# A change to a kernel

A Trainium2 kernel in raw Bass. Each change is traced through the code before it is run; then its result is given, and at the end why.

## The kernel

This version passes the check below. Parts that the changes do not touch are left out, as marked.

~~~python
from contextlib import ExitStack
import numpy as np
import concourse.bass as bass
from concourse import mybir
from concourse.alu_op_type import AluOpType as ALU
F32 = mybir.dt.float32
BF16 = mybir.dt.bfloat16
I32 = mybir.dt.int32
ACT = mybir.ActivationFunctionType
AX = mybir.AxisListType.X
P = 128
WIN = 32
GT = 4
PR = 2
GP = GT // PR
NG = 4
# ... lines 17 to 22 left out
def gnn_program(nc, x, src, dst, etype, eweight, W0, b0, W1, b1, W2, b2, Wih, Whh, bih, bhh, out):
    N, D = x.shape
    E = src.shape[0]
    T = W1.shape[0]
    KEYS = WIN * T
# ... lines 28 to 31 left out
    NBLK = 4
    PB = NT // PR // NBLK
    NCOL = NT + UT
    NW = -(-N // WIN)
    NPAD = NW * WIN
    LASTB = NPAD - WIN
# ... lines 38 to 40 left out
    assert D == P and KEYS == P and NCH * CW == N and CW <= P
    h0_tab = nc.dram_tensor("h0_tab", [N, D], F32).ap()
    p_tab = nc.dram_tensor("p_tab", [N, T * D], F32).ap()
    q_tab = nc.dram_tensor("q_tab", [NPAD, T * D], F32).ap()
# ... lines 45 to 48 left out
    q_rows = q_tab.rearrange("n (t d) -> (n t) d", t=T)
    with ExitStack() as ctx:
        def sb(name, shape, dt=F32):
            return ctx.enter_context(nc.sbuf_tensor(name, shape, dt))
# ... lines 53 to 77 left out
        top = sb("top", [PB, NBLK])
        low = sb("low", [PB, NBLK])
        bad = sb("bad", [PB, 5, NBLK])
# ... lines 81 to 84 left out
        nought = sb("nought", [P, 1])
# ... lines 86 to 88 left out
        iota = sb("iota", [P, KEYS])
# ... lines 90 to 101 left out
        hot = sb("hot", [P, NG, GT, KEYS])
# ... lines 103 to 106 left out
        qwin = sb("qwin", [P, NG, GP, D])
        nodehot = sb("nodehot", [P, NG, GT, WIN])
        nodew = sb("nodew", [P, NG, GT, WIN])
# ... lines 110 to 112 left out
        mv2 = sb("mv2", [P, 2, 2])
        sd2 = sb("sd2", [P, 2, 1])
        sd = sb("sd", [P, 1])
        rs = sb("rs", [P, 1])
        st = sb("st", [P, 3, T * D])
        h1b = sb("h1b", [P, 2, CW])
        h1s = h1b[:, 0, :]
        g_more = sb("g_more", [P, 2, GT, D])
        x1s = st[0:CW, 0, 2 * P:3 * P]
        w_raw = qwin[:, :, :, :].rearrange("p a b d -> p (a b) d")[:, 0:7, :]
        zrows = rows[:, 0, :, :].rearrange("p t d -> p (t d)")
        xstats = rows[0:CW, 1, :, :].rearrange("p t d -> p (t d)")[:, 0:NCH * 6].rearrange("p (c k) -> p c k", k=6)
        shift0, var0, sd0, rs0 = (rows[0:CW, 1, :, :].rearrange("p t d -> p (t d)")[:, (6 + i) * NCH:(7 + i) * NCH]
                                  for i in range(4))
        LIN = NCH * D
        x_rows = accs[0:CW, 0:LIN].rearrange("p (c d) -> p c d", d=D)
        TG = [(c, min(4, NCH - c)) for c in range(0, NCH, 4)]
        hot_rows = hot[:, :, :, :].rearrange("p a b k -> p a (b k)")
        def table_rows(k):
            m = accs[0:CW, LIN + k * 4 * D:LIN + (k + 1) * 4 * D] if k < len(TG) - 1 else G[0:CW, 0, :, :].rearrange("p t d -> p (t d)")
            return m[:, 0:TG[k][1] * D].rearrange("p (c d) -> p c d", d=D)
        x_lin = x.rearrange("(p c) d -> p c d", p=CW)
        h0_lin = h0_tab.rearrange("(p c) d -> p c d", p=CW)
        x_mod = x.rearrange("(c p) d -> p c d", p=CW)
        HALVES = (slice(0, 112), slice(112, CW))
        cntb = sb("cntb", [T + 1, 2, CW])
        g_cnt = cntb[:, 0, :]
        NGRP = NT // GT
        R0, R1 = 11, 12
        FW = D + T
        HR = 8
        NOCT = NT // (NBLK * PR)
        GO = NGRP // NOCT
        F0 = LIN
        assert NOCT == PB and F0 + R0 * GT * FW <= A0 and F0 + (len(TG) - 1) * 4 * D <= A0 and HR * GT * CW <= LIN
        from_t = nodehot[0:CW, :, :, :].rearrange("p a b n -> p (a b n)")[:, 0:NOCT]
        next_t = nodehot[0:CW, :, :, :].rearrange("p a b n -> p (a b n)")[:, NOCT:2 * NOCT]
        def slot0(k):
            return accs[:, F0 + k * GT * FW:F0 + (k + 1) * GT * FW].rearrange("p (t f) -> p t f", f=FW)
        def ones_of(k):
            return accs[:, k * GT * CW:(k + 1) * GT * CW].rearrange("p (t n) -> p t n", n=CW)
        def slot1(k):
            if k < NG:
                return G[:, k]
            if k < 2 * NG:
                return edge0[:, (k - NG) * GT * D:(k - NG + 1) * GT * D].rearrange("p (t d) -> p t d", d=D)
            if k < 2 * NG + 2:
                return g_more[:, k - 2 * NG]
            whole = (nodehot, nodew)[k - 2 * NG - 2][:, :, :, :].rearrange("p a b n -> p (a b n)")
            return whole.rearrange("p (t d) -> p t d", d=D)
        stf = st[:, :, :].rearrange("p a b -> p (a b)")
        gru = stf[:, 0:5 * CW].rearrange("p (a b) -> p a b", a=5)
        o_st = stf[:, 2 * T * D:2 * T * D + D]
        pb = [ctx.enter_context(nc.psum_tensor(f"bank{i}", [P, 512], F32)) for i in range(8)]
        s = {n: sem("s_" + n) for n in (
            "dst_in src_in typ_in w_in w0_in w0_set bias_in wload w12_in pads const qpad zero wT sets "
            "step scan flagsum oct rows_out masks prep baseout basein "
            "rel_go pstep floats rel_in keys_in preT preC wrap x_again "
            "stats0 sqrt0 norm0_a norm0_d norm0_p zeroed xs_pad tab tab_t tab_c tab_m tab_e "
            "idx0 dv0 hot0 out0 acc0 "
# ... lines 173 to 179 stand in the diff
        s_g1 = [sem(f"s_gather1_{q}") for q in range(R1)]
        s_ld = [sem(f"s_ld{q}") for q in range(2)]
        s_q = [sem(f"s_qwin{q}") for q in range(NG)]
        class Steps:
            def __init__(self, key, names, ahead=1):
                self.sem, self.names, self.m, self.ahead = s[key], names.split(), len(names.split()), ahead
            def start(self, eng):
                eng.sem_inc(self.sem, self.ahead * self.m)
            def at(self, name, c, back=0):
                return c * self.m + ((self.ahead - back) * self.m + self.names.index(name) + 1)
            def wait(self, eng, name, c, back=0):
                eng.wait_ge(self.sem, self.at(name, c, back))
            def done(self, ins):
                ins.then_inc(self.sem, 1)
        MD = Steps("mid_d", "x1 stats mean eps inv twice half rstd h q")
        MA = Steps("mid_a", "sums cnt x1 sqrt hT p zero")
        MP = Steps("mid_p", "agg hT p q")
        UD = Steps("upd_d", "rh pre diff zdiff new out")
        UA = Steps("upd_a", "agg r z n")
        UP = Steps("upd_p", "agg gates outT")
        RING = NG
        def apart(eng):
            eng.nop(nofuse=True)
        OCT = NBLK * PR * P
        n_full = E // OCT
        n_tail = E % OCT
        LR = 96
        assert 0 < n_tail and n_full == PB - 1 and LR < n_full
        def bcast(ap, n):
            return ap.unsqueeze(2).to_broadcast([ap.shape[0], ap.shape[1], n])
        def mid(ap, n):
            return ap.unsqueeze(1).to_broadcast([ap.shape[0], n, ap.shape[1]])
        def load_edges(eng, ap, to, pads, ev):
            flat = to.rearrange("p g e -> p (g e)")
            eng.dma_start(flat[0:LR, :], ap[0:LR * OCT].rearrange("(p e) -> p e", e=OCT)).then_inc(s[ev], 16)
            eng.wait_ge(s["pads"], pads)
            eng.dma_start(flat[LR:n_full, :], ap[LR * OCT:n_full * OCT].rearrange("(p e) -> p e", e=OCT)).then_inc(s[ev], 16)
            eng.dma_start(flat[n_full:PB, 0:n_tail], ap[E - n_tail:E].rearrange("(a e) -> a e", a=1)).then_inc(s[ev], 16)
        EDGES_IN = 3 * 16
        EDGE_BANK = (4, 6, 4, 6, 4, 6)
        iota_p = pb[1][:, 0:P]
        SUM_BANK = (0, 2, 3, 6)
        WLOADS = 4 * 16
        W12_IN = 4 * 16
        def sp_prologue(eng):
            load_edges(eng, dst, dst_i, 1, "dst_in")
            for i, (a, b) in enumerate(PIECES):
                if i == 1:
                    load_edges(eng, src, src_i, 2, "src_in")
                for h in HALVES:
                    eng.dma_start(x_rows[h, a:b, :], x_lin[h, a:b, :]).then_inc(s_x[i], 16)
            load_edges(eng, etype, typ_i, 3, "typ_in")
            load_edges(eng, eweight, w_a, 4, "w_in")
            for a, b in PIECES:
                for h in HALVES:
                    eng.dma_start(xs[h, a:b, 0:D], x_mod[h, a:b, :]).then_inc(s["x_again"], 16)
            for to, ap in ((w1a, W1[:, 0:D, :].rearrange("t f g -> f t g")), (w1b, W1[:, D:2 * D, :].rearrange("t f g -> f t g")),
                           (w2, W2.rearrange("t f g -> f t g"))):
                eng.dma_start(to[:, :, :], ap).then_inc(s["w12_in"], 16)
            eng.dma_start(b2s[:, :], b2).then_inc(s["w12_in"], 16)
# ... lines 240 to 249 left out
        def act_prologue(eng):
            eng.dma_start(w_raw[:, 0, :], W0).then_inc(s["w0_in"], 16)
            eng.dma_start(b0bc[:, :], b0.rearrange("(a d) -> a d", a=1).to_broadcast([P, D])).then_inc(s["bias_in"], 16)
            eng.dma_start(b1r[:, :], b1.rearrange("(a t) d -> a (t d)", a=1).to_broadcast([P, T * D])).then_inc(s["bias_in"], 16)
# ... lines 254 to 261 left out
        def act_w0(eng):
            eng.wait_ge(s["w0_in"], 17)
            eng.activation(w0t[:, :], pb[2][:, 0:D], ACT.Copy).then_inc(s["w0_set"], 1)
        def act_weights(eng):
            eng.wait_ge(s["wT"], 1)
            eng.activation(wih[:, :, :].rearrange("p k d -> p (k d)"), pb[0][:, 0:3 * D], ACT.Copy)
            eng.activation(whh[:, :, :].rearrange("p k d -> p (k d)"), pb[3][:, 0:3 * D], ACT.Copy)
            eng.activation(bg[:, :], pb[3][:, 384:390], ACT.Copy).then_inc(s["sets"], 1)
# ... lines 270 to 276 left out
        def act_float(eng, k, a, a_i):
            eng.wait_ge(s[k], EDGES_IN)
            eng.activation(a, a_i, ACT.Copy).then_inc(s["floats"], 1)
# ... lines 280 to 283 left out
        def act_edges(eng, arrays):
            for n in arrays:
# ... lines 286 to 290 left out
                for k in range(2):
                    ins = eng.activation(
                        to[:, 0:NT].rearrange("e (p k) -> e k p", k=2 * HK)[:, k * HK:(k + 1) * HK, :],
                        pb[b + k][:, 0:half].rearrange("e (k p) -> e k p", k=HK), ACT.Copy)
                ins.then_inc(s["preC"], 1)
        def act_wrap(eng, to, copied):
            eng.wait_ge(s["preC"], copied)
            eng.activation(to[:, NT:], to[:, 0:UT], ACT.Copy).then_inc(s["wrap"], 1)
# ... lines 299 to 336 left out
                eng.transpose(pb[0][:, k * D:(k + 1) * D], w_raw[:, 1 + k, :], ident[:, :])
            for k in range(3):
                eng.transpose(pb[3][:, k * D:(k + 1) * D], w_raw[:, 4 + k, :], ident[:, :])
            eng.transpose(pb[3][:, 384:390], bg_raw, ident[0:6, 0:6]).then_inc(s["wT"], 1)
        def pe_edges(eng, arrays):
            eng.wait_ge(s["prep"], 1)
            for n, (a, k, v) in list(enumerate(((src_a, "floats", 1), (typ_a, "floats", 2), (rel_a, "rel_in", 1),
                                           (w_a, "w_in", EDGES_IN), (src4_a, "keys_in", 1), (key_a, "keys_in", 2))))[arrays]:
                eng.wait_ge(s[k], v)
                if n == 0:
                    eng.wait_ge(s["masks"], 1)
                if n >= 2:
                    eng.wait_ge(s["preC"], n - 1)
                b = EDGE_BANK[n]
                for k in range(NBLK * PR):
                    c = k * PB % (NT // 2)
                    ins = eng.transpose(pb[b + 2 * k // (NBLK * PR)][:, c:c + PB],
                                        a[:, k // PR, k % PR * P:(k % PR + 1) * P], ident[0:PB, 0:PB])
                ins.then_inc(s["preT"], 1)
        def pool_prologue(eng):
            eng.memset(ones[:, :], 1.0).then_inc(s["const"], 1)
            eng.wait_ge(s["const"], 1)
            eng.affine_select(out=ident[:, :], in_=ones[:, :], compare_op=ALU.is_equal, fill=0.0, base=0,
                              pattern=[[-1, P]], channel_multiplier=1).then_inc(s["const"], 1)
            eng.iota(iota[:, :], [[1, KEYS]], base=0, channel_multiplier=0,
                     allow_small_or_imprecise_dtypes=True).then_inc(s["const"], 1)
            eng.iota(part[:, :], [[0, 1]], base=0, channel_multiplier=1, allow_small_or_imprecise_dtypes=True)
            eng.iota(tile_no[:, :], [[PR, NBLK]], base=0, channel_multiplier=PR * NBLK,
                     allow_small_or_imprecise_dtypes=True).then_inc(s["const"], 1)
            eng.memset(nought[:, :], 0.0)
            eng.memset(tiny[:, 0:1], 1.0).then_inc(s["const"], 1)
            eng.memset(zrows, 0.0).then_inc(s["qpad"], 1)
        def pool_edges(eng):
            eng.memset(xs[:, :, D:D + T], 0.0)
            eng.memset(xs[:, NCH, 0:D], 0.0).then_inc(s["xs_pad"], 1)
        in_order = [0]
        def seq(eng, ins):
            in_order[0] += 1
            ins.then_inc(s["step"], 1)
            eng.wait_ge(s["step"], in_order[0])
        def dve_pads(eng):
            eng.memset(dst_i[LR:PB, :, :], int(FAR)).then_inc(s["pads"], 1)
            eng.memset(src_i[LR:PB, :, :], 0).then_inc(s["pads"], 1)
            eng.memset(typ_i[LR:PB, :, :], 0).then_inc(s["pads"], 1)
            eng.memset(w_a[LR:PB, :, :], 0.0).then_inc(s["pads"], 1)
        def dve_scan(eng):
            eng.wait_ge(s["const"], 4)
            eng.wait_ge(s["dst_in"], EDGES_IN)
            eng.tensor_scalar(cap_a, dst_i, float(N - 1), None, ALU.min)
            eng.tensor_reduce(low[:, :], dst_i, AX, ALU.min)
            eng.tensor_copy(oct_f[:, 0:1], dst_i[:, 0, 0:1])
            eng.tensor_scalar(late[:, :], tile_no[:, :], CW / UT, -float(CW * (LAG - 1)) + 0.25, ALU.mult, ALU.add)
            seq(eng, eng.tensor_scalar(base_f[:, :], dst_i[:, :, 0], float(LASTB), None, ALU.min))
            eng.tensor_reduce(top[:, :], cap_a, AX, ALU.max)
            eng.tensor_scalar(oct_f[:, 1:2], oct_f[:, 0:1], 1.0 / CW, 0.5 / CW - 0.5, ALU.mult, ALU.add)
            seq(eng, eng.tensor_scalar(late[:, :], late[:, :], float(LASTB), None, ALU.min))
            eng.tensor_tensor(bad[:, 0, :], base_f[:, :], late[:, :], ALU.is_lt)
            eng.tensor_tensor(bad[:, 1, :], low[:, :], base_f[:, :], ALU.is_lt)
            eng.tensor_scalar(bad[:, 3, :], top[:, :], oct_f[:, 0:1], float(CW) - 0.5, ALU.subtract, ALU.is_gt)
            eng.tensor_scalar(bad[:, 4, :], low[:, :], oct_f[:, 0:1], None, ALU.is_lt)
# ... lines 397 to 403 stand in the diff
            seq(eng, eng.tensor_tensor(oct_f[:, 3:4], oct_f[:, 0:1], oct_f[:, 2:3], ALU.subtract))
            eng.tensor_scalar(oct_d[:, :], ident[0:PB, 0:PB], oct_f[:, 3:4], None, ALU.mult).then_inc(s["oct"], 1)
        def dve_flag(eng):
            eng.wait_ge(s["flagsum"], 1)
            seq(eng, eng.tensor_scalar(badp[:, 0:1], pb[4][:, 0:1], 0.5, None, ALU.is_gt))
            eng.tensor_copy(flag_i[:, :], badp[0:1, 0:1]).then_inc(s["prep"], 1)
            eng.tensor_scalar(badp[:, 1:2], badp[:, 0:1], -1.0, 1.0, ALU.mult, ALU.add).then_inc(s["prep"], 1)
            eng.wait_ge(s["prep"], 2)
            eng.tensor_scalar(base_f[:, :], base_f[:, :], badp[0:PB, 1:2], None, ALU.mult).then_inc(s["prep"], 1)
            seq(eng, eng.tensor_scalar(oct_f[:, 1:3], oct_f[:, 1:3], badp[0:PB, 1:2], None, ALU.mult))
            eng.tensor_copy(base_i[:, NBLK:NBLK + 1], oct_f[:, 1:2]).then_inc(s["prep"], 1)
            eng.wait_ge(s["prep"], 3)
            eng.tensor_copy(base_i[:, 0:NBLK], base_f[:, :]).then_inc(s["prep"], 1)
            eng.tensor_scalar(oct_f[:, 3:4], badp[0:PB, 1:2], float(CW), None, ALU.mult).then_inc(s["rel_go"], 1)
        def dve_masks(eng):
            eng.wait_ge(s["rows_out"], 1)
            eng.tensor_scalar(from_t, pb[5][0:CW, 0:PB], part[0:CW, :], None, ALU.is_le)
            eng.tensor_scalar(next_t, pb[5][0:CW, 0:PB], part[0:CW, :], None, ALU.is_gt).then_inc(s["masks"], 1)
        pool_order = [0]
        def pool_seq(eng, ins):
            pool_order[0] += 1
            ins.then_inc(s["pstep"], 1)
            eng.wait_ge(s["pstep"], pool_order[0])
        def pool_rel(eng):
            eng.wait_ge(s["rel_go"], 1)
            dst_o, rel_o, key_o = (a.rearrange("p g e -> p (g e)") for a in (dst_i, rel_a, key_a))
            pool_seq(eng, eng.tensor_scalar(rel_o, dst_o, oct_f[:, 2:3], None, ALU.subtract))
            pool_seq(eng, eng.tensor_scalar(key_o, rel_o, float(CW) - 0.5, oct_f[:, 3:4], ALU.is_gt, ALU.mult))
            eng.tensor_tensor(rel_o, rel_o, key_o, ALU.subtract).then_inc(s["rel_in"], 1)
        def dve_keys(eng):
            eng.wait_ge(s["rel_in"], 1)
            eng.wait_ge(s["floats"], 2)
            eng.scalar_tensor_tensor(src4_a, src_a, float(T), typ_a, ALU.mult, ALU.add).then_inc(s["keys_in"], 1)
            seq(eng, eng.tensor_tensor(cap_a, dst_i, bcast(base_f[:, :], PR * P), ALU.subtract))
            eng.scalar_tensor_tensor(key_a, cap_a, float(T), typ_a, ALU.mult, ALU.add).then_inc(s["keys_in"], 1)
        def dve_gate_bias(eng):
            eng.wait_ge(s["sets"], 1)
            eng.tensor_tensor(brz[:, :], bg[:, 0:2], bg[:, 3:5], ALU.add)
        def ln_dve(eng, S, A, c, src_rows, to):
            var, sq, r = mv[0:CW, 1:2], sd[0:CW, :], rs[0:CW, :]
            apart(eng)
            S.done(eng.bn_stats(stats[0:CW, 0, :], src_rows))
            S.wait(eng, "stats", c)
            apart(eng)
            S.done(eng.bn_aggr(mv[0:CW, :], stats[0:CW, 0, :]))
            S.wait(eng, "mean", c)
            S.done(eng.tensor_scalar(var, var, EPS, None, ALU.add))
            A.wait(eng, "sqrt", c)
            S.done(eng.reciprocal(r, sq))
            S.wait(eng, "inv", c)
            S.done(eng.scalar_tensor_tensor(sq, r, var, sq, ALU.mult, ALU.add))
            S.wait(eng, "twice", c)
            S.done(eng.reciprocal(r, sq))
            S.wait(eng, "half", c)
            S.done(eng.tensor_scalar(r, r, 2.0, None, ALU.mult))
            S.wait(eng, "rstd", c)
            S.done(eng.tensor_scalar(to, src_rows, mv[0:CW, 0:1], r, ALU.subtract, ALU.mult))
        def ln_act(eng, S, D_, c):
            D_.wait(eng, "eps", c)
            S.done(eng.activation(sd[0:CW, :], mv[0:CW, 1:2], ACT.Sqrt))
# ... lines 464 to 467 left out
        def dve_stats(eng, b):
# ... lines 469 to 471 left out
            seq(eng, ins)
        def dve_variance(eng, b):
# ... lines 474 to 478 left out
            seq(eng, eng.tensor_tensor(r, mean_e, mean_o, ALU.subtract))
            seq(eng, eng.scalar_tensor_tensor(r, r, 0.25, r, ALU.mult, ALU.mult))
            seq(eng, eng.scalar_tensor_tensor(va, va, 1.0 / D, r, ALU.mult, ALU.add))
            eng.tensor_scalar(va, va, EPS, None, ALU.add).then_inc(s["stats0"], 1)
        def dve_scales(eng, b):
# ... lines 484 to 486 left out
            seq(eng, eng.reciprocal(r, q))
            seq(eng, eng.tensor_tensor(r, r, va, ALU.mult))
            seq(eng, eng.tensor_tensor(q, r, q, ALU.add))
            seq(eng, eng.reciprocal(r, q))
# ... lines 491 to 522 left out
        def layer(eng, step, chunk, sweep_start=None, sweep_end=None):
# ... lines 524 to 549 left out
        def pairs_in(eng, key, g, back=0, p=0):
            eng.wait_ge(s[key], g.pair + (RING * GP - back * GP + p))
        def bases(eng, pair, many, top=LASTB):
            _, v = nc.values_load_multi_w_load_instructions(
                base_row[0:1, pair:pair + many], engines=[eng.engine], min_val=0, max_val=top,
# ... lines 555 to 558 left out
        def next_rownos(eng, layer_no, table, ev, g):
            eng.tensor_copy(rowno[:, layer_no, g.slot * GT:(g.slot + 1) * GT],
                            table[:, bass.ds(g.col + UT, GT)]).then_inc(s[ev], 1)
        def sums_in(eng, key, pairs):
            eng.wait_ge(s[key], pairs + RING * GP)
        def l0_pool(eng):
# ... lines 565 to 573 left out
            def step(j, n, q, w, left):
# ... lines 575 to 577 left out
                for t in range(GT):
                    k = g.slot * GT + t
                    eng.indirect_dma_start(G[:, g.slot, t, :], None, h0_tab,
                                           bass.IndirectOffsetOnAxis(rowno[:, 0, k:k + 1], 0)).then_inc(s_g0[g.slot], 16)
            layer(eng, step, lambda c, pairs, k: None, sweep_end=sweep_end)
        def l0_dve(eng):
# ... lines 584 to 590 left out
            def hots(g):
                cols = bass.ds(g.col, GT)
# ... lines 593 to 595 left out
                eng.tensor_tensor(nodehot[:, g.slot], mid(iota[:, 0:WIN], GT), bcast(rel_t[:, cols], WIN),
                                  ALU.is_equal).then_inc(s["dv0"], 1)
                eng.wait_ge(s["dv0"], g.gi + 1)
                eng.tensor_tensor(nodew[:, g.slot], nodehot[:, g.slot], bcast(w_t[:, cols], WIN),
                                  ALU.mult).then_inc(s["hot0"], 1)
            AHEAD = 2
            def step(j, n, q, w, left):
# ... lines 603 to 608 left out
                for p in range(GP):
                    b = w * WIN
                    pairs_in(eng, "acc0", g, p=p)
                    a = acc0[:, bass.ds(b, WIN)]
                    eng.tensor_tensor(a, o[:, p * WIN:(p + 1) * WIN], a, ALU.add)
                    a = cnt[:, bass.ds(b, WIN)]
                    eng.tensor_tensor(a, o[0:T + 1, 256 + p * WIN:256 + (p + 1) * WIN], a, ALU.add).then_inc(s["acc0"], 1)
# ... lines 616 to 618 left out
            def sweep_end(w):
                eng.wait_ge(s["hot0"], (w + 1) * (NB * NG) + RING)
                eng.tensor_scalar(rel_t[:, :], rel_t[:, :], float(-WIN), None, ALU.add).then_inc(s["shift"], 1)
                eng.wait_ge(s["shift"], w + 1)
            def chunk(c, pairs, k):
                xc = xs[0:CW, bass.ds(c, 1), 0:D].rearrange("p a d -> p (a d)")
# ... lines 625 to 637 left out
        def l0_act(eng):
            h0_stored(eng)
            eng.wait_ge(s["preT"], 6)
            eng.activation(accs[:, A0:], nought[:, :].to_broadcast([P, NPAD * T - A0]), ACT.Copy).then_inc(s["zeroed"], 1)
            MA.start(eng)
            def chunk(c, pairs, k):
                cols = bass.ds(c * CW, CW)
                if k == 0:
# ... lines 646 to 648 left out
                    MA.done(eng.activation(st[:, 0, 0:CW], acc0[:, cols], ACT.Copy))
                    MA.done(eng.activation(g_cnt[:, :], cnt[:, cols], ACT.Copy))
                if k == 1:
                    MD.wait(eng, "x1", c)
                    MA.done(eng.activation(xs[0:CW, bass.ds(c, 1), 0:D].rearrange("p a d -> p (a d)"), x1s, ACT.Copy))
# ... lines 654 to 658 left out
                if k == 2:
                    MP.wait(eng, "p", c)
                    eng.wait_ge(s["st_p"], c * 16 + 16)
                    MA.done(eng.activation(st[0:CW, 1, :], pb[7][0:CW, :], ACT.Copy))
                if k == 3:
                    eng.activation(acc0[:, cols], nought[:, :].to_broadcast([P, CW]), ACT.Copy)
                    MA.done(eng.activation(cnt[:, cols], nought[0:T + 1, :].to_broadcast([T + 1, CW]), ACT.Copy))
            layer(eng, lambda *a: None, chunk)
        def l0_pe(eng):
# ... lines 668 to 672 left out
            def step(j, n, q, w, left):
# ... lines 674 to 678 left out
                for t in range(GT):
                    p = t // PR
                    eng.matmul(o[:, p * WIN:(p + 1) * WIN], G[:, g.slot, t, :], nodew[:, g.slot, t, :],
                               start=t % PR == 0, stop=t % PR == PR - 1)
                for t in range(GT):
                    p = t // PR
                    ins = eng.matmul(o[0:T + 1, 256 + p * WIN:256 + (p + 1) * WIN], typew[:, g.slot, t, :],
# ... lines 686 to 707 left out
        def l0_sp(eng):
            def store(kind, to, ap):
                eng.dma_start(to, ap).then_inc(s["st_" + kind], 16)
            def chunk(c, pairs, k):
                if k == 0:
                    MA.wait(eng, "cnt", c)
                    store("c", c_tab[bass.ds(c * T, T), :], g_cnt[0:T, :])
                if k == 1:
                    MA.wait(eng, "hT", c)
                    store("h", h_tab[bass.ds(c * P, P), :], h1s[:, :])
                if k == 2:
                    MA.wait(eng, "p", c)
                    store("p", p_tab[bass.ds(c * CW, CW), :], st[0:CW, 1, :])
                if k == 3:
                    MD.wait(eng, "q", c)
                    store("q", q_tab[bass.ds(c * CW, CW), :], st[0:CW, 2, :])
            layer(eng, lambda *a: None, chunk)
        ALL_STORED = 16 + 16 * NCH
        def l1_pool(eng):
# ... lines 727 to 736 left out
            def step(j, n, q, w, left):
# ... lines 738 to 741 left out
                for t in range(GT):
                    k = g.slot * GT + t
                    eng.indirect_dma_start(G[:, g.slot, t, :], None, p_rows,
                                           bass.IndirectOffsetOnAxis(rowno[:, 1, k:k + 1], 0)).then_inc(s_g1[g.slot], 16)
            layer(eng, step, lambda c, pairs, k: None, sweep_end=sweep_end)
        def l1_sp(eng):
            for k in ("st_p", "st_q", "st_h", "st_c"):
                eng.wait_ge(s[k], ALL_STORED)
            def chunk(c, pairs, k):
                if k == 0:
                    UD.wait(eng, "diff", c, 1)
                    eng.dma_start(h1s[:, :], h_tab[bass.ds(c * P, P), :]).then_inc(s["upd_ld"], 16)
                    eng.dma_start(g_cnt[0:T, :], c_tab[bass.ds(c * T, T), :]).then_inc(s["upd_ld"], 16)
                if k == NG - 1:
                    UD.wait(eng, "out", c)
                    eng.dma_start(out[bass.ds(c * CW, CW), :], o_st[0:CW, :]).then_inc(s["upd_st"], 16)
            AHEAD = NG // 2
            def windows(g, w):
                eng.wait_ge(*grp("exp1", g, NG))
                for p in range(GP):
                    b = w * WIN
                    eng.dma_start(qwin[:, g.slot, p, :], q_rows[bass.ds(b * T, KEYS), :]).then_inc(s_q[g.slot], 16)
# ... lines 764 to 771 left out
        def l1_dve(eng):
# ... lines 773 to 781 left out
            def hots(g):
                eng.wait_ge(*grp("out1", g, NG))
                eng.tensor_tensor(hot[:, g.slot], mid(iota[:, :], GT), bcast(key_t[:, bass.ds(g.col, GT)], KEYS),
# ... lines 785 to 792 left out
            def step(j, n, q, w, left):
# ... lines 794 to 799 left out
                for p in range(GP):
                    pairs_in(eng, "acc1", g, p=p)
                    a = accs[:, bass.ds(w * WIN * T, KEYS)]
                    eng.tensor_tensor(a, pb[4 + g.two][:, p * KEYS:(p + 1) * KEYS], a, ALU.add).then_inc(s["acc1"], 1)
# ... lines 804 to 807 left out
            def sweep_end(w):
                eng.wait_ge(s["hot1"], (w + 1) * (NB * NG) + RING)
                eng.tensor_scalar(key_t[:, :], key_t[:, :], float(-KEYS), None, ALU.add).then_inc(s["shift"], 1)
                eng.wait_ge(s["shift"], w + (1 + NW))
                eng.wait_ge(s["swept1"], w + 1)
            def chunk(c, pairs, k):
# ... lines 814 to 819 left out
                if k == 2:
# ... lines 821 to 828 left out
                    UD.done(eng.tensor_tensor(o_st[0:CW, :], pb[7][0:CW, 256:256 + D],
                                              xs[0:CW, bass.ds(c, 1), 0:D].rearrange("p a d -> p (a d)"), ALU.add))
            layer(eng, step, chunk, sweep_start, sweep_end)
        def l1_act(eng):
# ... lines 833 to 836 left out
            def hot_copy(g):
                eng.wait_ge(*grp("tr1", g))
                eng.wait_ge(*grp("exp1", g, 2))
                eng.activation(hotT[:, g.two, :], pb[g.two][:, :], ACT.Copy).then_inc(s["tc1"], 1)
# ... lines 841 to 853 left out
            def chunk(c, pairs, k):
                if k == 0:
                    UP.wait(eng, "agg", c)
                    UP.wait(eng, "gates", c, 1)
                    UA.done(eng.activation(gru[:, 0, :], pb[6][:, 0:CW], ACT.Copy))
# ... lines 859 to 868 left out
        def l1_pe(eng):
# ... lines 870 to 882 left out
            def expand(g):
                eng.wait_ge(*grp("tc1", g))
                eng.wait_ge(s_q[g.slot], g.loaded)
                eng.wait_ge(*grp("sum1", g, 2))
                for t in range(GT):
                    ins = eng.matmul(pb[2 + g.two][:, t * D:(t + 1) * D], hotT[:, g.two, t * P:(t + 1) * P],
                                     qwin[:, g.slot, t // PR, :], start=True, stop=True)
                ins.then_inc(s["exp1"], 1)
            def sums(g):
                eng.wait_ge(*grp("relu1", g))
                pairs_in(eng, "acc1", g, back=1)
                for t in range(GT):
                    p = t // PR
                    ins = eng.matmul(pb[4 + g.two][:, p * KEYS:(p + 1) * KEYS], rows[:, g.two, t, :], hot[:, g.slot, t, :],
# ... lines 897 to 909 left out
            def chunk(c, pairs, k):
                agg, h = gru[:, 0, :], h1s[:, :]
                if k == 0:
# ... lines 913 to 915 left out
                    keys = accs[:, bass.ds(c * (CW * T), CW * T)].rearrange("p (n t) -> p t n", t=T)
# ... lines 917 to 942 left out
        def f0_pool(eng):
# ... lines 944 to 946 left out
            for g in range(NGRP):
                if g >= R0:
                    eng.wait_ge(s["out0"], g - R0 + 1)
                for t in range(GT):
                    k = g * GT + t
                    eng.indirect_dma_start(slot0(g % R0)[:, t, 0:D], None, h0_tab,
                                           bass.IndirectOffsetOnAxis(src_t[:, k:k + 1], 0)).then_inc(s_g0[g % R0], 16)
        D_STATS, A_ROOT, D_NRM, P_TURN, A_HID, P_P, P_Q, A_P, D_Q = 1, 1, 6, 7, 7, 12, 13, 12, 15
        SEEN0, WEIGHED0 = 6, 4
        def f0_dve(eng):
# ... lines 957 to 959 left out
            eng.tensor_copy(iota_p, iota[:, :]).then_inc(s["iota_set"], 1)
            eng.wait_ge(s["iota_set"], 1)
# ... lines 962 to 969 left out
            def variance(c):
                xc, mean_var, var = xs[0:CW, c, 0:D], mv2[0:CW, c % 2, :], mv2[0:CW, c % 2, 1:2]
                eng.wait_ge(s["acc0"], ready(c) // GO)
                if c >= 2:
                    eng.wait_ge(s["c_nrm"], c - 1)
                seq(eng, eng.bn_stats(stats[0:CW, 0, :], xc))
                seq(eng, eng.bn_aggr(mean_var, stats[0:CW, 0, :]))
                eng.tensor_scalar(var, var, EPS, None, ALU.add).then_inc(s["c_var"], 1)
            def normalize(c):
                xc, sq, r = xs[0:CW, c, 0:D], sd2[0:CW, c % 2, :], rs[0:CW, :]
                mean, var = mv2[0:CW, c % 2, 0:1], mv2[0:CW, c % 2, 1:2]
                eng.wait_ge(s["c_var"], c + 1)
                eng.wait_ge(s["c_sqrt"], c + 1)
                if c:
                    eng.wait_ge(s["c_nrm"], c)
                seq(eng, eng.reciprocal(r, sq))
                seq(eng, eng.scalar_tensor_tensor(sq, r, var, sq, ALU.mult, ALU.add))
                seq(eng, eng.reciprocal(r, sq))
                if c:
                    eng.wait_ge(s["c_hT"], c)
                eng.tensor_scalar(st[0:CW, 0, P:2 * P], xc, mean, r, ALU.subtract, ALU.mult).then_inc(s["c_nrm"], 1)
            def q_out(c):
                eng.wait_ge(s["c_q"], c + 1)
                eng.wait_ge(s["st_q"], c * 16 + 16)
                eng.tensor_tensor(st[0:CW, 2, :], pb[5][0:CW, :], b1r[0:CW, :], ALU.add).then_inc(s["c_qe"], 1)
            def gather_sums(o, b):
                eng.wait_ge(s["out0"], (o + 1) * GO)
                if o:
                    eng.wait_ge(s["acc0"], o)
                else:
                    eng.wait_ge(s["x_again"], X_AGAIN)
                got = pb[SUM_BANK[o % 4]][0:CW, 0:FW]
                for n, m in ((0, from_t), (1, next_t)):
                    a = xs[0:CW, bass.ds(b + n, 1), :].rearrange("p a f -> p (a f)")
                    ins = eng.scalar_tensor_tensor(a, got, m[:, o:o + 1], a, ALU.mult, ALU.add)
                ins.then_inc(s["acc0"], 1)
            for g in range(-SEEN0, STEPS0):
                if g + SEEN0 < NGRP:
                    hots(g + SEEN0)
                o = (g - GO) // GO
                if (g - GO) % GO == 0 and 0 <= o < NOCT:
                    if o % 4 == 0:
                        first = bases(eng, NT // PR + o, 4, NCH - 1)
                    gather_sums(o, first[o % 4])
                if (c := chunk_at(g, D_NRM)) is not None:
                    normalize(c)
                if (c := chunk_at(g, D_STATS)) is not None:
                    variance(c)
                if (c := chunk_at(g, D_Q)) is not None:
                    q_out(c)
        def f0_act(eng):
            h0_stored(eng)
            eng.wait_ge(s["preT"], 6)
            ZW = -(-(NPAD * T - A0) // NCH)
            def zero(ap):
                eng.activation(ap, nought[0:ap.shape[0], :].to_broadcast([ap.shape[0], ap.shape[1]]), ACT.Copy).then_inc(s["zeroed"], 1)
            def weigh(g):
                G0 = slot0(g % R0)
                eng.wait_ge(s_g0[g % R0], 16 * GT * (g // R0 + 1))
                for t in range(GT):
                    ins = eng.activation(G0[:, t, 0:D], G0[:, t, 0:D], ACT.Copy, scale=w_t[:, g * GT + t:g * GT + t + 1])
                ins.then_inc(s["dv0"], 1)
            def root(c):
                eng.wait_ge(s["c_var"], c + 1)
                if c >= 2:
                    eng.wait_ge(s["c_nrm"], c - 1)
                eng.activation(sd2[0:CW, c % 2, :], mv2[0:CW, c % 2, 1:2], ACT.Sqrt).then_inc(s["c_sqrt"], 1)
            def hidden(c):
                eng.wait_ge(s["c_hT"], c + 1)
                if c >= 2:
                    eng.wait_ge(s["c_q"], c - 1)
                eng.wait_ge(s["st_h"], max(c, 1) * 16)
                eng.wait_ge(s["st_c"], max(c, 1) * 16)
                eng.activation(h1b[:, c % 2, :], pb[4][:, 0:CW], ACT.Relu, scale=2.0)
                eng.activation(cntb[0:T, c % 2, :], pb[4][0:T, 128:128 + CW], ACT.Copy).then_inc(s["c_h1"], 1)
            def p_out(c):
                eng.wait_ge(s["c_p"], c + 1)
                eng.wait_ge(s["st_p"], c * 16 + 16)
                eng.activation(st[0:CW, 1, :], pb[7][0:CW, :], ACT.Copy).then_inc(s["c_pe"], 1)
# ... lines 1049 to 1054 stand in the diff
                if (c := chunk_at(g, A_HID)) is not None:
                    hidden(c)
                if (c := chunk_at(g, A_ROOT)) is not None:
                    root(c)
                if (c := chunk_at(g, A_P)) is not None:
                    p_out(c)
                    clear(c)
                if g == 0:
                    zero(accs[:, HR * GT * CW:LIN])
                    zero(accs[:, F0 + R0 * GT * FW:A0])
            eng.wait_ge(s["out0"], NGRP)
            zero(accs[:, 0:HR * GT * CW])
            for k in range(R0):
                zero(accs[:, F0 + k * GT * FW:F0 + (k + 1) * GT * FW])
        def f0_pe(eng):
            eng.wait_ge(s["preC"], 6)
            eng.wait_ge(s["sets"], 1)
            eng.wait_ge(s["w12_in"], W12_IN)
            def group(g):
                eng.wait_ge(s["hot0"], g + 1)
                eng.wait_ge(s["dv0"], g + 1)
                o = g // GO
                if g % GO == 0 and o >= 4:
                    eng.wait_ge(s["acc0"], o - 3)
                for t in range(GT):
                    n = g % GO * GT + t
                    ins = eng.matmul(pb[SUM_BANK[o % 4]][0:CW, 0:FW], ones_of(g % HR)[:, t, :], slot0(g % R0)[:, t, :],
                                     start=n == 0, stop=n == GO * GT - 1)
                ins.then_inc(s["out0"], 1)
            def turned(c):
                eng.wait_ge(s["c_nrm"], c + 1)
                if c:
                    eng.wait_ge(s["c_h1"], c)
                eng.transpose(pb[4][:, 0:CW], st[0:CW, 0, P:2 * P], ident[0:CW, 0:CW])
                eng.transpose(pb[4][0:T, 128:128 + CW], xs[0:CW, c, D:FW], ident[0:CW, 0:CW]).then_inc(s["c_hT"], 1)
            def p_rows_of(c):
                eng.wait_ge(s["c_h1"], c + 1)
                if c:
                    eng.wait_ge(s["c_pe"], c)
                eng.matmul(pb[7][0:CW, :], h1b[:, c % 2, :], w1a[:, :, :].rearrange("f t g -> f (t g)"),
                           start=True, stop=True).then_inc(s["c_p"], 1)
            def q_rows_of(c):
                eng.wait_ge(s["c_h1"], c + 1)
                if c:
                    eng.wait_ge(s["c_qe"], c)
                eng.matmul(pb[5][0:CW, :], h1b[:, c % 2, :], w1b[:, :, :].rearrange("f t g -> f (t g)"),
                           start=True, stop=True).then_inc(s["c_q"], 1)
            for g in range(STEPS0):
                if g < NGRP:
                    group(g)
                if (c := chunk_at(g, P_TURN)) is not None:
                    turned(c)
                if (c := chunk_at(g, P_P)) is not None:
                    p_rows_of(c)
                if (c := chunk_at(g, P_Q)) is not None:
                    q_rows_of(c)
        def f0_sp(eng):
            for c in range(NCH):
                eng.wait_ge(s["c_h1"], c + 1)
                eng.wait_ge(s["st_c"], c * 16 + 16)
                eng.wait_ge(s["st_h"], c * 16 + 16)
                eng.dma_start(c_tab[c * T:(c + 1) * T, :], cntb[0:T, c % 2, :]).then_inc(s["st_c"], 16)
                eng.dma_start(h_tab[c * P:(c + 1) * P, :], h1b[:, c % 2, :]).then_inc(s["st_h"], 16)
                eng.wait_ge(s["c_pe"], c + 1)
                for h in (HALVES if c == NCH - 1 else (slice(0, CW),)):
                    eng.dma_start(p_tab[c * CW + h.start:c * CW + h.stop, :], st[h, 1, :]).then_inc(s["st_p"], 16)
                eng.wait_ge(s["c_qe"], c + 1)
                eng.dma_start(q_tab[c * CW:(c + 1) * CW, :], st[0:CW, 2, :]).then_inc(s["st_q"], 16)
        def f1_pool(eng):
            eng.wait_ge(s["out0"], NGRP)
            eng.wait_ge(s["preC"], 5)
            eng.wait_ge(s["st_p"], ALL_STORED + 16)
            for g in range(NGRP):
                if g >= R1:
                    eng.wait_ge(s["sum1"], g - R1 + 1)
                for t in range(GT):
                    k = g * GT + t
                    eng.indirect_dma_start(slot1(g % R1)[:, t, :], None, p_rows,
                                           bass.IndirectOffsetOnAxis(src4_t[:, k:k + 1], 0)).then_inc(s_g1[g % R1], 16)
# ... lines 1134 to 1145 stand in the diff
                eng.dma_start(h1b[:, c % 2, :], h_tab[c * P:(c + 1) * P, :]).then_inc(s_ld[c % 2], 16)
                eng.dma_start(cntb[0:T, c % 2, :], c_tab[c * T:(c + 1) * T, :]).then_inc(s_ld[c % 2], 16)
            def finished(c):
                eng.wait_ge(s["u_add"], c + 1)
                eng.dma_start(out[c * CW:(c + 1) * CW, :], o_st[0:CW, :]).then_inc(s["upd_st"], 16)
            for g in range(-2, STEPS1):
                if g + 2 < NGRP:
                    if g % 2 == 0:
                        base = bases(eng, (g + 2) * GP, 2 * GP)
                    windows(g + 2, base)
                if (c := chunk_at(g, -2)) is not None:
                    node_rows(c)
                if (c := chunk_at(g, 5)) is not None:
                    finished(c)
            eng.wait_ge(s["upd_st"], 16 * NCH + 16)
        def f1_dve(eng):
            h0_stored(eng)
            dve_gate_bias(eng)
            def hots(g):
                if g >= NG:
                    eng.wait_ge(s["out1"], g - NG + 1)
                eng.tensor_tensor(hot[:, g % NG], mid(iota_p, GT), bcast(key_t[:, g * GT:(g + 1) * GT], KEYS),
                                  ALU.is_equal).then_inc(s["hot1"], 1)
            def total(g):
                eng.wait_ge(s["exp1"], g + 1)
                eng.wait_ge(s_g1[g % R1], 16 * GT * (g // R1 + 1))
                if g >= 2:
                    eng.wait_ge(s["out1"], g - 1)
                eng.tensor_tensor(rows[:, g % 2], pb[2 + g % 2][:, :].rearrange("p (t d) -> p t d", d=D), slot1(g % R1),
                                  ALU.add).then_inc(s["sum1"], 1)
            d, n_, z, r = gru[:, 4, :], gru[:, 3, :], gru[:, 2, :], gru[:, 1, :]
            def candidate(c):
                eng.wait_ge(s["u_rz"], c + 1)
                if c:
                    eng.wait_ge(s["u_out"], c)
                seq(eng, eng.scalar_tensor_tensor(d, pb[7][:, 128:128 + CW], bg[:, 5:6], r, ALU.add, ALU.mult))
                eng.tensor_tensor(d, pb[7][:, 0:CW], d, ALU.add).then_inc(s["u_pre"], 1)
            def blend(c):
                eng.wait_ge(s["u_tanh"], c + 1)
                seq(eng, eng.tensor_tensor(d, h1b[:, c % 2, :], n_, ALU.subtract))
                seq(eng, eng.tensor_tensor(d, d, z, ALU.mult))
                eng.tensor_tensor(d, d, n_, ALU.add).then_inc(s["u_new"], 1)
            def add_x(c):
                eng.wait_ge(s["u_out"], c + 1)
                eng.wait_ge(s["upd_st"], c * 16 + 16)
                eng.tensor_tensor(o_st[0:CW, :], pb[7][0:CW, 256:256 + D], xs[0:CW, c, 0:D], ALU.add).then_inc(s["u_add"], 1)
            for g in range(-3, STEPS1):
                if g + 3 < NGRP:
                    hots(g + 3)
                if 0 <= g + 1 < NGRP:
                    total(g + 1)
                if (c := chunk_at(g, 4)) is not None:
                    add_x(c)
                if (c := chunk_at(g, 2)) is not None:
                    candidate(c)
                if (c := chunk_at(g, 3)) is not None:
                    blend(c)
                if 0 <= g < NGRP:
                    if g == 0:
                        eng.wait_ge(s["zeroed"], R0 + 3)
                        eng.wait_ge(s["c_zero"], NCH)
# ... lines 1207 to 1209 left out
                    for p in range(GP):
                        if g or p:
                            eng.wait_ge(s["acc1"], g * GP + p)
                        a = accs[:, bass.ds(base[g % NG * GP + p] * T, KEYS)]
                        eng.tensor_tensor(a, pb[4 + g % 2][:, p * KEYS:(p + 1) * KEYS], a, ALU.add).then_inc(s["acc1"], 1)
        def f1_act(eng):
            eng.activation(tiny[:, 1:2], tiny[:, 0:1], ACT.Sigmoid)
            def hot_copy(g):
# ... lines 1218 to 1220 left out
                eng.activation(hotT[:, g % 2, :], pb[0][:, :], ACT.Copy).then_inc(s["tc1"], 1)
# ... lines 1222 to 1224 left out
            def agg_copy(c):
# ... lines 1226 to 1228 left out
                eng.activation(gru[:, 0, :], pb[6][:, 0:CW], ACT.Copy).then_inc(s["u_aggc"], 1)
# ... lines 1230 to 1251 left out
        def f1_pe(eng):
            eng.wait_ge(s["acc0"], NOCT)
            for k in ("c_h1", "c_pe", "c_qe"):
# ... lines 1255 to 1262 left out
            def expand(g):
                eng.wait_ge(s["tc1"], g + 1)
                eng.wait_ge(s_q[g % NG], 16 * GP * (g // NG + 1))
                if g >= 2:
                    eng.wait_ge(s["sum1"], g - 1)
                for t in range(GT):
                    ins = eng.matmul(pb[2 + g % 2][:, t * D:(t + 1) * D], hotT[:, g % 2, t * P:(t + 1) * P],
                                     qwin[:, g % NG, t // PR, :], start=True, stop=True)
                ins.then_inc(s["exp1"], 1)
            def sums(g):
# ... lines 1273 to 1275 left out
                for t in range(GT):
                    p = t // PR
                    ins = eng.matmul(pb[4 + g % 2][:, p * KEYS:(p + 1) * KEYS], rows[:, g % 2, t, :], hot[:, g % NG, t, :],
# ... lines 1279 to 1399 left out
def kernel(**inputs):
# ... lines 1401 to 1404 left out
    for name in _INS:
        a = np.ascontiguousarray(inputs[name])
        arrays[f"in_{name}_dram"] = a
        args.append(nc.dram_tensor(f"in_{name}_dram", a.shape, mybir.dt.from_np(a.dtype), kind="ExternalInput").ap())
    out = nc.dram_tensor("out_0_dram", inputs["x"].shape, F32, kind="ExternalOutput").ap()
# ... lines 1410 to 1412 left out
~~~

## The check

Each version is built for the chip and then run in the instruction-level simulator with its race detector on. The run must end, and the outputs must be finite and agree with the reference within bounds. A version can fail by a data race, a semaphore race, a deadlock, NaN or inf, wrong values, a read of memory that it has not written, or a refusal by the build. The simulator fills memory that was never written with NaN and refuses most reads of bytes that still belong to an earlier tile. The race detector takes semaphore waits and drains, with what follows from them, as order. Queue order serves between TensorE's matmuls and transposes, except in the row-tile case below; on another engine it does not order a compute instruction's write after an earlier compute instruction's read, whatever the distance. It also counts as data races, when nothing orders them, two engines on one PSUM bank and 32-partition quadrant, reads included; two matmuls from different row tiles of one tiling mode into one bank and quadrant; and two Pool instructions in which different Q7 cores both read or both write the same 16 partitions, the cores being counted from each operand's start partition. A wait on an engine's compute instruction covers its earlier compute instructions. Most reads of SBUF or PSUM bytes last written under another tensor's name are refused, padding included.

## Change 1, to the kernel above

~~~diff
--- before.py
+++ after.py
@@ -173,7 +173,7 @@
             "idx1 hot1 tr1 tc1 exp1 sum1 relu1 out1 acc1 "
             "swept0 swept1 shift "
             "mid_d mid_a mid_p st_c st_h st_p st_q upd_d upd_a upd_p upd_ld upd_st "
-            "iota_set c_var c_sqrt c_nrm c_hT c_h1 c_p c_pe c_q c_qe c_zero "
+            "qwin_pad iota_set c_var c_sqrt c_nrm c_hT c_h1 c_p c_pe c_q c_qe c_zero "
             "u_agg u_aggc u_gate u_rz u_pre u_tanh u_new u_out u_add").split()}
         s_x = [sem(f"s_x{i}") for i in range(NPC)]
         s_g0 = [sem(f"s_gather0_{q}") for q in range(R0)]
@@ -397,7 +397,7 @@
             eng.tensor_scalar(oct_f[:, 1:2], oct_f[:, 1:2], MAGIC, None, ALU.add)
             seq(eng, eng.tensor_tensor(top[:, :], top[:, :], base_f[:, :], ALU.subtract))
             eng.tensor_scalar(oct_f[:, 1:2], oct_f[:, 1:2], -MAGIC, None, ALU.add)
-            seq(eng, eng.tensor_scalar(bad[:, 2, :], top[:, :], float(WIN) - 0.5, None, ALU.is_gt))
+            seq(eng, eng.tensor_scalar(bad[:, 2, :], top[:, :], float(WIN - 1) - 0.5, None, ALU.is_gt))
             eng.tensor_reduce(badp[0:PB, 0:1], bad[:, :, :], mybir.AxisListType.XY, ALU.max).then_inc(s["scan"], 1)
         def dve_octets(eng):
             seq(eng, eng.tensor_scalar(oct_f[:, 2:3], oct_f[:, 1:2], float(CW), None, ALU.mult))
@@ -1049,6 +1049,8 @@
             def clear(c):
                 part_c = accs[:, A0 + c * ZW:min(A0 + (c + 1) * ZW, NPAD * T)]
                 eng.activation(part_c, nought[:, :].to_broadcast([P, part_c.shape[1]]), ACT.Copy).then_inc(s["c_zero"], 1)
+            pad = qwin[3 * WIN:P, :, :, :].rearrange("p a b d -> p (a b d)")
+            eng.activation(pad, nought[3 * WIN:P, :].to_broadcast([P - 3 * WIN, pad.shape[1]]), ACT.Copy).then_inc(s["qwin_pad"], 1)
             for g in range(-WEIGHED0, STEPS0):
                 if g + WEIGHED0 < NGRP:
                     weigh(g + WEIGHED0)
@@ -1134,12 +1136,13 @@
         def f1_sp(eng):
             for k in ("st_p", "st_q", "st_h", "st_c"):
                 eng.wait_ge(s[k], ALL_STORED + (16 if k == "st_p" else 0))
+            eng.wait_ge(s["qwin_pad"], 1)
             def windows(g, base):
                 if g >= NG:
                     eng.wait_ge(s["exp1"], g - NG + 1)
                 for p in range(GP):
                     b = base[g % 2 * GP + p]
-                    eng.dma_start(qwin[:, g % NG, p, :], q_rows[bass.ds(b * T, KEYS), :]).then_inc(s_q[g % NG], 16)
+                    eng.dma_start(qwin[0:KEYS - T, g % NG, p, :], q_rows[bass.ds(b * T, KEYS - T), :]).then_inc(s_q[g % NG], 16)
             def node_rows(c):
                 if c >= 2:
                     eng.wait_ge(s["u_new"], c - 1)
~~~

### Trace

1. Hunks in order.
 - Semaphore list: new name `qwin_pad`.
 - `dve_scan`: the limit for `bad[:, 2, :]` goes from 31.5 to 30.5.
 - `f0_act`: ACT zeroes `qwin[96:128]`, all slots, and increments `qwin_pad`.
 - `f1_sp`: waits `qwin_pad` ≥ 1, and each window DMA moves `KEYS - T` rows into `qwin[0:KEYS - T]`.

2. Numbers. `KEYS == P` gives KEYS = 128, and WIN = 32 gives T = 4, so a window is 124 rows, or 31 nodes. Partitions 124..127 of `qwin` are no longer loaded on the fast path.

3. Semaphore budget. The string holds 95 names with the new one. The rings add 11 + 12 + 2 + 4, plus NPC. The Trainium skill's architecture page gives 256 on the core, of which some are reserved; one more is not a concern on the printed count.

4. Does `expand` read unwritten bytes? `qwin[:, g % NG, t // PR, :]` as moving operand reads all 128 partitions. The DMA writes 0..123, and the ACT write covers 96..127 over NG*GP*D = 1024 columns, all eight (slot, p) pairs. So 124..127 hold 0.0 under the name `qwin`. Later DMAs (g = 4, a middle 100, the last) never touch 124..127, so one fill lasts.

5. Can an edge need a missing row? Key = (dst - base)*4 + type. With the flag clear, `top - base_f` > 30.5 is false, so the difference is at most 30 and the key at most 123. `bad[:, 1, :]` rules out dst below base. Pads keep dst = FAR in `dst_i`; `cap_a` there is recomputed as `dst_i - base`, presumably far beyond 127 (the value of FAR is not printed), so they match no `iota` column as before. Rows 124..127 of `hotT` are 0 and meet 0.0: product 0, no NaN.

6. Does the stricter flag harm tail blocks? Fully padded blocks have base LASTB and top N - 1, a difference of N - 1 - NPAD + 32. This is 31 only if N is a multiple of 32, and then the flag would be set and the general path taken. That path's `l1_sp` still loads `KEYS` full rows and does not wait on `qwin_pad`. Values are right either way; the value of N is not printed.

7. Does the pad write race with `w_raw`, which aliases `qwin` blocks 0..6? PE transposes read `w_raw`, the last batch ending `.then_inc(s["wT"], 1)`. `act_weights` waits `wT` 1 and increments `sets`. The call site is left out, but order can be inferred: `f0_pe` waits `sets` before any `out0`, and `f0_act` ends after `eng.wait_ge(s["out0"], NGRP)`. Were `act_weights` behind `f0_act` on ACT, the passing code would hang. So ACT has waited on `wT` before the fill. W0's transpose is likewise waited on by `act_w0` (`w0_in` 17), whose result the h0 gathers need before `out0` can move. The weight DMAs landed before those transposes read them.

8. Fill against window DMAs. Partitions 96..123 are written by both. SP's `eng.wait_ge(s["qwin_pad"], 1)` stands before the first `windows`, and the increment rides on the ACTIVATE itself, so it fires on completion. PE then waits `s_q` at 16*GP*(g//NG+1): 32 for g = 0, 64 for g = 4. The chain ACT, SP, DMA, PE orders the read of 124..127 too.

9. Deadlock? The fill follows only `h0_stored` and `preT` 6, both already ahead of everything in `f0_act`. SP reaches its wait after `f0_sp`'s stores, which depend on ACT work issued after the fill. Nothing circular.

10. Is the source `nought` ready? Pool writes it before `tiny`, whose increment makes `const` 4; DVE's `dve_scan` waits for 4, and the edge work behind `preT` 6 runs through `floats`, `prep` and `keys_in` that follow DVE. The order therefore reaches ACT.

11. Legality. Output and input both start at partition 96 with 32 partitions, SBUF, fp32, dim 0 stepping one row; the sliced free dims are contiguous, so the flattening holds. The DMA has 124 partitions, splitting over 4 engines by the skill's k rule; HWDGE still adds 16. The source range ends at (LASTB + 31)*4, inside `q_tab`.

12. Reuse. `windows(g)` still waits `exp1` g - NG + 1 before overwriting a slot: g = 4 needs 1, freeing slot 0.

13. Weighing. The riskiest new access is the ACT fill over `w_raw` bytes, closed by `eng.wait_ge(s["wT"], 1)`; next the read of rows 124..127, closed by the fill and `qwin_pad`. The tightened limit matches the shortened window exactly. No fault found; the forecast is a pass, with left-out call sites as the residual doubt.

Verdict before the run: it passes the check (chance of passing: 91 in 100).

### Result

The version passed the check. It also gave the right result on a Trainium2 chip.

## Why change 1 passed

A near version read memory that it had not written, or went out of bounds:

~~~text
RuntimeError: Attempt to read data for sbuf tensor qwin (id: 45) accessed memory that's partially uninitialized
~~~

From that version to this one:

~~~diff
--- before.py
+++ after.py
@@ -174,5 +174,5 @@
             "swept0 swept1 shift "
             "mid_d mid_a mid_p st_c st_h st_p st_q upd_d upd_a upd_p upd_ld upd_st "
-            "iota_set c_var c_sqrt c_nrm c_hT c_h1 c_p c_pe c_q c_qe c_zero "
+            "qwin_pad iota_set c_var c_sqrt c_nrm c_hT c_h1 c_p c_pe c_q c_qe c_zero "
             "u_agg u_aggc u_gate u_rz u_pre u_tanh u_new u_out u_add").split()}
         s_x = [sem(f"s_x{i}") for i in range(NPC)]
@@ -1050,4 +1050,6 @@
                 part_c = accs[:, A0 + c * ZW:min(A0 + (c + 1) * ZW, NPAD * T)]
                 eng.activation(part_c, nought[:, :].to_broadcast([P, part_c.shape[1]]), ACT.Copy).then_inc(s["c_zero"], 1)
+            pad = qwin[3 * WIN:P, :, :, :].rearrange("p a b d -> p (a b d)")
+            eng.activation(pad, nought[3 * WIN:P, :].to_broadcast([P - 3 * WIN, pad.shape[1]]), ACT.Copy).then_inc(s["qwin_pad"], 1)
             for g in range(-WEIGHED0, STEPS0):
                 if g + WEIGHED0 < NGRP:
@@ -1135,4 +1137,5 @@
             for k in ("st_p", "st_q", "st_h", "st_c"):
                 eng.wait_ge(s[k], ALL_STORED + (16 if k == "st_p" else 0))
+            eng.wait_ge(s["qwin_pad"], 1)
             def windows(g, base):
                 if g >= NG:
~~~

The weak point is `expand`, whose matmul reads all 128 partitions of `qwin[:, g % NG, t // PR, :]` while the shortened DMA writes only `qwin[0:KEYS - T, ...]`, that is 0..123. The near version keeps that DMA without the fill, and its message names `qwin` as "partially uninitialized". `w_raw` aliases blocks 0..6 of the eight, so earlier weight loads had written those; likely the read is of partitions 124..127 in block 7, slot 3 with p = 1, first used at g = 3.

Here ACT zeroes partitions 96..127 of all eight blocks under the name `qwin`, and `eng.wait_ge(s["qwin_pad"], 1)` puts the fill before the window loads that overwrite 96..123. The loads' `s_q` increments then order PE behind it. The fill cannot destroy weights still in use: `act_weights` waits `wT`, and `sets` must be given before `out0` can move.

Values hold because `float(WIN - 1) - 0.5` keeps the difference to 30 and the key to 123 on this path. Rows 124..127 of the one-hot are therefore 0, and a zero row must still be finite: 0 times NaN is NaN. The deciding rule, from the check and the message, is that a matmul operand's every byte must have been written, even where its weight is zero.

The trace in hindsight. Step 4 decided it, with step 8 for the order. Step 10 is false: "`tiny`, whose increment makes `const` 4". The increments are `ones` 1, `ident` 2, `iota` 3, `tile_no` 4, `tiny` 5, so `dve_scan`'s wait for 4 does not cover `nought`. What covers it is Pool's later `rel_in` increment, which `pe_edges` waits for before `preT` reaches 6; `pool_rel` itself follows the prologue, since `rel_go` depends on `const`. Step 7 placed the left-out `act_weights` call by a hang argument, and the printed waits support it. Step 5 left FAR unprinted and step 6 left N; the pass shows the outputs within bounds for the tested inputs only.

To carry over. When a DMA into an operand buffer is shortened but the matmul still reads every partition, check in each slot who writes the remaining rows, aliases included, and that the fill is ordered before the first overlapping load.
